# A change to a kernel

A Trainium2 kernel in raw Bass. Each change is traced through the code before it is run; then its result is given, and at the end why.

## The inputs

From the reference program:

~~~python
kernel_name = 'mk_vit_tower_d1_tok_img768_r4_859951'
~~~

The reference program's inputs, by name, type and shape:

~~~text
x: float32 [16, 3, 112, 112]
L0_tok_conv_w: float32 [192, 3, 16, 16]
L0_tok_conv_b: float32 [192]
L0_tok_pos_table: float32 [1024, 192]
L0_attn_W_Q: float32 [12, 192, 64]
L0_attn_b_Q: float32 [12, 64]
L0_attn_W_K: float32 [12, 192, 64]
L0_attn_b_K: float32 [12, 64]
L0_attn_W_V: float32 [12, 192, 64]
L0_attn_b_V: float32 [12, 64]
L0_attn_W_O: float32 [12, 64, 192]
L0_attn_b_O: float32 [192]
L0_ffn_gate_w: float32 [8, 192]
L0_ffn_w13: float32 [8, 1024, 192]
L0_ffn_w2: float32 [8, 192, 512]
L0_ffn_norm_w: float32 [8, 192]
~~~

## The kernel

This version passes the check below. Parts that the changes do not touch are left out, as marked.

~~~python
from contextlib import ExitStack
import numpy as np
import concourse.bass as bass
from concourse import mybir
IMAGES, CHANNELS, SIDE, PATCH = 16, 3, 112, 16
PER_SIDE = SIDE // PATCH
TOK = PER_SIDE * PER_SIDE
D = 192
DA, DR = 128, 64
HEADS, DH = 12, 64
QKV = HEADS * DH
HP = HEADS // 2
EXPERTS, TOPK, HID = 8, 2, 512
N = IMAGES * TOK
CAP = -(-5 * TOPK * N // (4 * EXPERTS))
GRID = 32
PT = 2 * TOK
PAIRS = IMAGES // 2
PH = 4
SLOT = 64
EVEN = TOK + 1
KC = CHANNELS * PATCH * PATCH // 128
STRIDE = 256
EROWS = (CAP + 1) // 2
EC = 2 * EROWS
JT = HID // 128
XW = D + 4
LAID = 112
PER = N // LAID
# ... lines 30 to 35 stand in the diff
    ALU, ACT, AX = mybir.AluOpType, mybir.ActivationFunctionType, mybir.AxisListType
    slots = nc.dram_tensor("slots", [EXPERTS * STRIDE, XW], f32, kind="Internal").ap()
    parts = nc.dram_tensor("parts", [TOPK * N + EXPERTS * STRIDE, D], f32, kind="Internal").ap()
    bases = nc.dram_tensor("bases", [N, D], f32, kind="Internal").ap()
    with ExitStack() as ctx:
        def sb(name, shape, dt=f32):
            return ctx.enter_context(nc.sbuf_tensor(name, shape, dt))
        def sem(name):
            return ctx.enter_context(nc.semaphore(name))
# ... lines 45 to 47 left out
        wos = sb("wos", [128, 2, HP, D], f32r)
        columns = sb("columns", [128, 128 + 3 * HP + 2 * EXPERTS + TOK])
        ident = columns[:, 0:128]
        bq, bk, bv = (columns[:, 128 + w * HP:128 + (w + 1) * HP] for w in range(3))
        gatew = columns[0:D // 2, 128 + 3 * HP:128 + 3 * HP + 2 * EXPERTS].rearrange("q (c e) -> q c e", c=2)
        mask = columns[:, 128 + 3 * HP + 2 * EXPERTS:]
        rowwise = sb("rowwise", [PT, 3 * D + TOPK * EXPERTS + TOPK * PAIRS])
        posb, convb, bo = (rowwise[:, w * D:(w + 1) * D] for w in range(3))
        eno = rowwise[:, 3 * D:3 * D + TOPK * EXPERTS].rearrange("q (k e) -> q k e", k=TOPK)
# ... lines 57 to 63 stand in the diff
        y = sb("y", [PT, 2, D])
        yA = sb("yA", [128, 2, PH, 128], f32r)
        yR = sb("yR", [128, PH, 128], f32r)
        qT = sb("qT", [128, HP, PH, 2, SLOT])
        kB = sb("kB", [128, HP, PH, 2, 2, TOK])
# ... lines 69 to 75 left out
        smax = sb("smax", [128, 2, HEADS])
        ssum = sb("ssum", [128, 2, HEADS])
        srec = sb("srec", [128, 2, HEADS])
        probT = sb("probT", [128, HEADS, 2, TOK])
# ... lines 80 to 95 stand in the diff
        oneh = sb("oneh", [PT, 2, TOPK, EXPERTS])
        both = sb("both", [PT, 2, EXPERTS], bf16)
        seen = sb("seen", [PT, EXPERTS], bf16)
        gap = sb("gap", [PT, 2])
        ratio = sb("ratio", [PT, 2])
        picked = sb("picked", [PT, TOPK, EXPERTS])
        place = sb("place", [PT, TOPK])
        far = sb("far", [PT, TOPK])
        first = sb("first", [PT, 2, TOPK])
        slotf = sb("slotf", [PT, TOPK])
        slot = sb("slot", [PT, PH, TOPK], u32)
        wsum = sb("wsum", [PT, 1])
        share = sb("share", [PT, 2, TOPK])
        csum = sb("csum", [PT, 1])
        base = sb("base", [PT, 2, D])
        W13 = 2 * HID
        RAW = 2 * W13 + 2
        raw13 = [raw[:, j * RAW:(j + 1) * RAW] for j in range(2)]
        wo = raw[:, 0:HP * D].rearrange("q (c d) -> q c d", c=HP)
        wsp = wqkv[:].rearrange("q w s c n -> q (w s c n)")[:, 0:8 * W13].rearrange("q (j s c n) -> q j s c n", j=2, s=2, c=2)
# ... lines 116 to 129 left out
        part = kflat[0:LAID, PER * D:3 * PER * D].rearrange("q (k n) -> q k n", k=TOPK)
        ps = ctx.enter_context(nc.psum_tensor("ps", [128, 8, 512], f32))
        ld_columns, ld_rowwise, ld_before, ld_wo, zeroed = (sem(x) for x in ("ld_columns", "ld_rowwise", "ld_before", "ld_wo", "zeroed"))
        ld_conv = [sem(f"ld_conv{j}") for j in range(2)]
        ld_x = [sem(f"ld_x{p}") for p in range(PH)]
        ld_qkv = [sem(f"ld_qkv{w}") for w in range(3)]
        ld_w = [sem(f"ld_w{j}") for j in range(2)]
        ld_d = [sem(f"ld_d{j}") for j in range(2)]
        ld_e = [sem(f"ld_e{j}") for j in range(2)]
# ... lines 139 to 152 stand in the diff
        scattered = [[sem(f"scattered{a}{k}") for k in range(TOPK)] for a in range(2)]
        based = [sem(f"based{a}") for a in range(2)]
        dve_seq, pool_seq = sem("dve_seq"), sem("pool_seq")
        et_done, gu_done, down_done = sem("et_done"), sem("gu_done"), sem("down_done")
        zehi_ready, zelo_ready, sg_ready, hT_ready = (sem(x) for x in ("zehi_ready", "zelo_ready", "sg_ready", "hT_ready"))
        ehi_ready, elo_ready, toke_ready, ye_ready = (sem(x) for x in ("ehi_ready", "elo_ready", "toke_ready", "ye_ready"))
        sent = [[sem(f"sent{j}{r}") for r in range(2)] for j in range(2)]
        ld_base = sem("ld_base")
        ld_part = [[sem(f"ld_part{k}{b}") for b in range(2)] for k in range(TOPK)]
        summed_ready, stored = sem("summed_ready"), sem("stored")
        CA = KC // 2
        FIRST, LAST = range(PH), range(PH, PAIRS)
        block = ctx.enter_context(nc.Block())
        def conv_bank(p):
            return PH + p if p < PH else 6
        def yt_bank(p):
            return p if p < PH else 7 if p < PAIRS - 2 else p % 2
        STEPS = range(-2, PAIRS + 2)
        def in_pairs(p):
            return 0 <= p < PAIRS
        def embedded(s):
            return (s + PH + 2,) if -2 <= s < 2 else ()
        @block.sync
        def _(sp):
            def load_w13(e, j):
                sp.dma_start(raw13[j], w13[e]).then_inc(ld_w[j], 16)
# ... lines 179 to 193 left out
            sp.dma_start(wo, w_o).then_inc(ld_wo, 16)
            for e in range(EXPERTS):
                sp.dma_start(slots[e * STRIDE:(e + 1) * STRIDE, :], blank[e * STRIDE:(e + 1) * STRIDE, :]).then_inc(zeroed, 16)
            sp.dma_start(parts[0:TOPK * N, :].rearrange("(q n) d -> q (n d)", q=LAID), zeros).then_inc(zeroed, 16)
# ... lines 198 to 202 left out
            sp.wait_ge(conv_done, PAIRS)
            for j in range(2):
                load_w2(j, j)
            for p in range(PAIRS):
                sp.wait_ge(base_ready, p + 1)
                sp.dma_start(bases[p * PT:(p + 1) * PT, :], base[:, p % 2, :]).then_inc(based[p % 2], 16)
            for a in range(2):
                for k in range(TOPK):
                    sp.wait_ge(scattered[a][k], 16 * PAIRS // 2)
            load_slots(0, 0)
            load_slots(1, 1)
            for a in range(2):
                sp.wait_ge(based[a], 16 * PAIRS // 2)
            sp.dma_start(acc, bases.rearrange("(q n) d -> q (n d)", q=LAID)).then_inc(ld_base, 16)
            for e in range(EXPERTS - 2):
                j = e % 2
                sp.wait_ge(elo_ready, e + 1)
# ... lines 220 to 239 left out
        def _(pe):
            mm = nc.tensor.matmul
            def conv(p):
                pe.wait_ge(ld_x[p % PH], 16 * (1 + p // PH))
# ... lines 244 to 250 stand in the diff
                    last = mm(ps[0:PT, conv_bank(p), 0:D], xp[:, p % PH, c, :], convw[:, c, :], start=(c == 0), stop=(c == KC - 1))
                last.then_inc(conv_done, 1)
            def transpose_y(p):
                bank = yt_bank(p)
                pe.wait_ge(y_ready, p + 1)
                if p == PH:
                    pe.wait_ge(h_ready, PH)
                    pe.wait_ge(bo_ready, 1)
                elif p == PH + 1:
                    pe.wait_ge(ylo_ready, p)
                elif p > PH:
                    pe.wait_ge(sm_ready, PH)
                nc.tensor.transpose(ps[:, bank, 0:PT], y[:, p % 2, 0:DA], ident[0:PT, 0:PT])
                nc.tensor.transpose(ps[0:DR, bank, 128:128 + PT], y[:, p % 2, DA:D], ident[0:PT, 0:PT]).then_inc(yt_done, 1)
            def values(p):
                pe.wait_ge(wlo_ready, 3)
                pe.wait_ge(ylo_ready, p + 1)
# ... lines 268 to 270 left out
                for j in range(2):
# ... lines 272 to 277 left out
                    last = mm(o, yR[:, q, :], wqkv[:, 2, 1, 1, c], start=False, stop=True)
                last.then_inc(v_done, 1)
            def queries_keys(half):
                pe.wait_ge(ylo_ready, PH * (half + 1))
                for n in range(2 * HP):
# ... lines 283 to 287 left out
                    if n >= 4:
                        if n - 4 < HP:
                            pe.wait_ge(q_ready, HP * half + n - 3)
                        else:
                            pe.wait_ge(k0_ready, HP * half + n - 3 - HP)
                            pe.wait_ge(k1_ready, HP * half + n - 3 - HP)
# ... lines 294 to 301 left out
                    mm(o, wqkv[:, w, 1, 1, c], tokens(yR[:]), start=False, stop=True).then_inc(qk_done, 1)
            def scores(p):
                if p >= 1:
                    pe.wait_ge(sm_ready, p)
                for hp in range(HP):
                    if p % PH == 0:
                        if hp == 0:
                            pe.wait_ge(q_ready, HP * (p // PH + 1))
                        for ready in (k0_ready, k1_ready):
                            pe.wait_ge(ready, HP * (p // PH) + max(hp + 1, 3))
                    for i in range(2):
                        last = mm(ps[SLOT * i:SLOT * (i + 1), hp // 3, (hp % 3) * PT:(hp % 3 + 1) * PT], qT[:, hp, p % PH, i, :],
                                  kB[:, hp, p % PH, i].rearrange("p a t -> p (a t)"), start=True, stop=True)
                last.then_inc(s_done, 1)
            def transpose_p(p):
                pe.wait_ge(p_ready, p + 1)
                pe.wait_ge(v_ready, p + 1)
                for hp in range(HP):
                    last = nc.tensor.transpose(ps[:, 2 + hp // 3, (hp % 3) * 128:(hp % 3 + 1) * 128],
                                               prob[:, p % 2, 2 * hp:2 * hp + 2].rearrange("p a t -> p (a t)"), ident[:])
                last.then_inc(pt_done, 1)
            def outputs(p):
# ... lines 324 to 326 left out
                for hp in range(HP):
                    for a in range(2):
                        hd = 2 * hp + a
                        last = mm(ps[DH * a:DH * (a + 1), 4 + hp // 3, (hp % 3) * PT:(hp % 3 + 1) * PT],
                                  v[:, p % PH, DH * hd:DH * (hd + 1)], probT[:, hd].rearrange("p i t -> p (i t)"), start=True, stop=True)
                last.then_inc(z_done, 1)
# ... lines 333 to 339 stand in the diff
                for c in range(HP):
                    mm(ps[0:PT, 6, 0:D], zs[:, p % 2, 0, c, :], wos[:, 0, c, :], start=(c == 0), stop=False)
# ... lines 342 to 359 stand in the diff
                if p >= 1:
                    pe.wait_ge(seen_ready, p)
                mm(ps[0:PT, 7, 264:264 + EXPERTS], earlier[:], both[:, p % 2, :], start=True, stop=False)
                mm(ps[0:PT, 7, 264:264 + EXPERTS], ones[:], seen[:], start=False, stop=True).then_inc(before_done, 1)
            def bias_values():
                pe.wait_ge(ld_wo, 16)
# ... lines 366 to 372 stand in the diff
                    mm(ps[:, bank, :], filler[:, 0:128], filler[:], start=True, stop=True)
            pe.wait_ge(filler_ready, 1)
            keep_busy(8, 0)
# ... lines 376 to 382 left out
            keep_busy(8, conv_bank(0))
            transpose_y(PH - 1)
            keep_busy(6, conv_bank(0))
# ... lines 386 to 388 left out
            for s in STEPS:
                if in_pairs(s):
                    transpose_p(s)
                if in_pairs(s + 2) and s != PH - 2:
# ... lines 393 to 400 stand in the diff
                    project(s - 1)
                if in_pairs(s - 2):
                    logits(s - 2)
                if in_pairs(s + 1) and s != 1:
                    values(s + 1)
                if s == -1:
                    bias_values()
                if s == PH - 2:
# ... lines 409 to 420 stand in the diff
            def transpose_x(e, j):
                for r in range(2):
                    c = r * EROWS
                    nc.tensor.transpose(ps[:, j, c:c + EROWS], xe[0:EROWS, j, r, 0:DA], ident[0:EROWS, 0:EROWS])
                    last = nc.tensor.transpose(ps[0:DR, j, EC + c:EC + c + EROWS], xe[0:EROWS, j, r, DA:D], ident[0:EROWS, 0:EROWS])
                last.then_inc(et_done, 1)
            def gate_up(e):
                j = e % 2
                pe.wait_ge(zehi_ready, e + 1)
                pe.wait_ge(elo_ready, e + 1)
                for jt in range(JT):
                    if e >= 1:
                        pe.wait_ge(hT_ready, JT * (e - 1) + jt + 1)
                    for u in range(2):
                        o = ps[:, 2 + jt, u * EC:(u + 1) * EC]
                        w = slice(u * HID + 128 * jt, u * HID + 128 * (jt + 1))
                        mm(o, wsp[:, j, 0, 0, w], zeA[:, j, 0, :], start=True, stop=False)
                        mm(o, wsp[:, j, 1, 0, w], zeA[:, j, 0, :], start=False, stop=False)
                        if jt == 0 and u == 0:
# ... lines 440 to 442 left out
                        last = mm(o, wsp[:, j, 1, 1, w], zeR[:, j, :], start=False, stop=True)
                    last.then_inc(gu_done, 1)
            def down(e):
# ... lines 446 to 448 left out
                for r in range(2):
                    if e >= 1:
                        pe.wait_ge(ye_ready, 2 * (e - 1) + r + 1)
                    for jt in range(JT):
                        last = mm(ps[0:EROWS, 6 + r, 0:D], hT[:, j, jt, r * EROWS:(r + 1) * EROWS], w2s[:, j, jt, :],
                                  start=(jt == 0), stop=(jt == JT - 1))
                    last.then_inc(down_done, 1)
# ... lines 456 to 469 left out
        def _(act):
            A = nc.scalar.activation
# ... lines 472 to 474 left out
            def y_hi(p):
# ... lines 476 to 478 left out
                A(yR[0:DR, q, :].rearrange("q (i s) -> q i s", i=2)[:, :, 0:TOK], ps[0:DR, bank, 128:128 + PT].rearrange("q (i t) -> q i t", i=2),
                  ACT.Copy).then_inc(yhi_ready, 1)
            def queries_keys(half, some):
                for n in some:
                    w, hp = n // HP, n % HP
                    act.wait_ge(qk_done, 2 * HP * half + n + 1)
                    o = ps[:, (0, 1, 4, 5)[n % 4], 0:2 * PH * EVEN].rearrange("p (s t) -> p s t", t=EVEN)
                    if w:
                        A(kB[0:DH, hp].rearrange("q p i a t -> q (p i) a t")[:, :, 0, :], o[0:DH, :, 0:TOK], ACT.Identity,
                          bias=bk[0:DH, hp:hp + 1]).then_inc(k0_ready, 1)
                    else:
                        A(qT[:, hp].rearrange("q a i s -> q (a i) s")[:, :, 0:TOK], o[:, :, 0:TOK], ACT.Identity,
                          bias=bq[:, hp:hp + 1]).then_inc(q_ready, 1)
            def split_qkv(w):
                act.wait_ge(ld_qkv[w], 16)
                A(wqkv[:, w, 0].rearrange("q c n -> q (c n)"), raw[:, 2 * QKV * w:2 * QKV * (w + 1)], ACT.Copy).then_inc(whi_ready, 1)
            def diagonal(p):
# ... lines 496 to 498 left out
                for i in range(2):
                    for a in range(2):
                        last = A(probT[SLOT * i:SLOT * i + TOK, a::2, i, :].rearrange("k (b h) t -> k b h t", b=2),
                                 ps[SLOT * a:SLOT * a + TOK, 2:4, 0:384].rearrange("k b (h q) -> k b h q", q=128)[:, :, :, SLOT * i:SLOT * i + TOK],
                                 ACT.Copy)
                last.then_inc(pt_ready, 1)
# ... lines 505 to 512 stand in the diff
                    act.wait_ge(pt_done, p - 1)
                A(prob[:, p % 2, :, 0:TOK], sm[:, p % 2], ACT.Exp).then_inc(exp_ready, 1)
            def values(p):
                act.wait_ge(v_done, p + 1)
                A(v[:, p % PH, :].rearrange("r (j n) -> r j n", j=2), ps[:, 2:4, 0:384], ACT.Copy).then_inc(v_ready, 1)
            def outputs(p):
                act.wait_ge(z_done, p + 1)
# ... lines 520 to 544 stand in the diff
            split_qkv(1)
            y_hi(1)
            y_hi(2)
# ... lines 548 to 552 left out
            queries_keys(0, range(HP))
            A(bvx[:], bv[:, :, None].to_broadcast([128, HP, PT]), ACT.Copy).then_inc(bvx_ready, 1)
            queries_keys(0, range(HP, 2 * HP))
            for s in STEPS:
                if in_pairs(s):
# ... lines 558 to 565 stand in the diff
                if in_pairs(s + 1):
                    values(s + 1)
                if s == -2:
                    act.wait_ge(ld_wo, 16)
                    A(wos[:, 0], wo, ACT.Copy).then_inc(wohi_ready, 1)
                if in_pairs(s + 2) and s != PH - 2:
                    exponentials(s + 2)
                if s == PH - 2:
                    y_hi(PAIRS - 1)
# ... lines 575 to 586 stand in the diff
                A(zeA[:, j, 0, :], ps[:, j, 0:EC], ACT.Copy, scale=raw13[j][:, 2 * W13:2 * W13 + 1])
                A(zeR[0:DR, j, :], ps[0:DR, j, EC:2 * EC], ACT.Copy, scale=raw13[j][0:DR, 2 * W13 + 1:2 * W13 + 2]).then_inc(zehi_ready, 1)
            def silu(e, jt):
                act.wait_ge(gu_done, JT * e + jt + 1)
                if e >= 1:
                    act.wait_ge(hT_ready, JT * (e - 1) + jt + 1)
                A(sg[:, jt, :], ps[:, 2 + jt, 0:EC], ACT.Silu).then_inc(sg_ready, 1)
            def weigh(e):
                j = e % 2
                act.wait_ge(toke_ready, e + 1)
                for r in range(2):
                    if e >= 2:
# ... lines 599 to 608 stand in the diff
                silu(0, jt)
            for e in range(EXPERTS):
                if e + 1 < EXPERTS:
# ... lines 612 to 620 stand in the diff
            for j in range(2):
                for r in range(2):
                    act.wait_ge(sent[j][r], 16 * EXPERTS // 2)
# ... lines 624 to 626 left out
        def _(pool):
            P = nc.gpsimd
            P.memset(filler[:], 0.0).then_inc(filler_ready, 1)
            P.memset(mhalf[:], -0.5)
            P.memset(yA[:].bitcast(f32), 0.0)
            P.memset(yR[:].bitcast(f32), 0.0).then_inc(y_zeroed, 1)
            P.memset(qT[:], 0.0)
# ... lines 634 to 639 stand in the diff
            def power(out_, tmp, in_, scale, eps):
                nonlocal n
# ... lines 642 to 652 stand in the diff
                P.tensor_tensor(h[:, p, :], h[:, p, :], bo[:], ALU.add).then_inc(hb_ready, 1)
            def shift(p):
                pool.wait_ge(smax_ready, p + 1)
                P.tensor_tensor(sm[:, p % 2], sm[:, p % 2], smax[:, p % 2, :, None].to_broadcast([128, HEADS, TOK]), ALU.subtract).then_inc(sx_ready, 1)
            def scatter(p):
                pool.wait_ge(row_ready, p + 1)
# ... lines 659 to 661 left out
                for k in range(TOPK):
                    P.indirect_dma_start(slots, bass.IndirectOffsetOnAxis(slot[:, p % PH, k:k + 1], 0), row[:, p % 2, k, :], None,
                                         bounds_check=EXPERTS * STRIDE - 1, oob_is_err=False).then_inc(scattered[p % 2][k], 16)
            for p in FIRST:
                norm(p)
            for s in STEPS:
                for p in embedded(s - 1):
                    norm(p)
                if in_pairs(s):
                    biased(s)
# ... lines 672 to 682 stand in the diff
                    scatter(s - 2)
                if s == PH - 2:
                    shift(s + 2)
            for e in range(EXPERTS):
                for r in range(2):
                    pool.wait_ge(toke_ready, e + 1)
                    pool.wait_ge(ye_ready, 2 * e + r + 1)
                    P.indirect_dma_start(parts, bass.IndirectOffsetOnAxis(toke[:, e, r:r + 1], 0), ye[0:EROWS, e % 2, r, :], None,
                                         bounds_check=TOPK * N + EXPERTS * STRIDE - 1, oob_is_err=True).then_inc(sent[e % 2][r], 16)
        @block.vector
        def _(dve):
            V = nc.vector
            n = 0
            def mark(ins):
                nonlocal n
                n += 1
                ins.then_inc(dve_seq, 1)
                return n
            def then(ins):
                dve.wait_ge(dve_seq, mark(ins))
            def embed(p):
                dve.wait_ge(conv_done, p + 1)
                V.tensor_tensor(h[:, p, :], ps[0:PT, conv_bank(p), 0:D], posb[:], ALU.add).then_inc(h_ready, 1)
# ... lines 706 to 708 left out
            def norm(p):
# ... lines 710 to 712 left out
                V.tensor_scalar(y[:, p % 2, :], h[:, p, :], mv[:, p % 2, 0:1], rstd[:, p % 2:p % 2 + 1], ALU.subtract, ALU.mult).then_inc(y_ready, 1)
            def y_lo(p):
# ... lines 715 to 719 left out
                V.tensor_tensor(two(yR[DR:128, q, :])[:, :, 0:TOK], two(ps[0:DR, bank, 128:128 + PT]), two(yR[0:DR, q, :].bitcast(f32))[:, :, 0:TOK],
                                ALU.subtract).then_inc(ylo_ready, 1)
            def keys(half, some):
                for hp in some:
                    m = HP + hp
                    dve.wait_ge(qk_done, 2 * HP * half + m + 1)
                    o = ps[DH:128, (0, 1, 4, 5)[m % 4], 0:2 * PH * EVEN].rearrange("q (s t) -> q s t", t=EVEN)
                    V.tensor_scalar(kB[DH:128, hp].rearrange("q p i a t -> q (p i) a t")[:, :, 1, :], o[:, :, 0:TOK], bk[DH:128, hp:hp + 1], None,
                                    ALU.add).then_inc(k1_ready, 1)
            def soften(p):
# ... lines 730 to 733 left out
                for b in range(2):
                    last = V.scalar_tensor_tensor(sm[:, a, 6 * b:6 * b + 6, :], ps[:, b, 0:3 * PT].rearrange("q (h t) -> q h t", t=TOK), DH ** -0.5,
                                                  mask[:, None, :].to_broadcast([128, 6, TOK]), ALU.mult, ALU.add)
                last.then_inc(sm_ready, 1)
                dve.wait_ge(sm_ready, p + 1)
                V.reduce_max(smax[:, a, :], sm[:, a], AX.X).then_inc(smax_ready, 1)
            def normalise(p):
# ... lines 741 to 743 left out
                then(V.reciprocal(srec[:, a, :], ssum[:, a, :]))
                V.tensor_tensor(prob[:, a, :, 0:TOK], prob[:, a, :, 0:TOK], srec[:, a, :, None].to_broadcast([128, HEADS, TOK]), ALU.mult).then_inc(p_ready, 1)
            def outputs_lo(p):
# ... lines 747 to 779 stand in the diff
                    V.tensor_scalar(first[:, a, :], topi[:, a, 0:TOPK], float(STRIDE), None, ALU.mult)
                    dve.wait_ge(dve_seq, onehot)
                    V.tensor_tensor(both[:, a, :], oneh[:, a, 0, :], oneh[:, a, 1, :], ALU.add).then_inc(both_ready, 1)
                    dve.wait_ge(ratio_ready, r + 1)
                    then(V.tensor_scalar(wsum[:], ratio[:, a:a + 1], 1.0, None, ALU.add))
                    then(V.reciprocal(share[:, a, 0:1], wsum[:]))
                    then(V.tensor_tensor(share[:, a, 1:2], share[:, a, 0:1], ratio[:, a:a + 1], ALU.mult))
            def place_and_normalise(r, z, p):
                a, q, b = r % 2, r % PH, p % 2
                if in_pairs(r):
                    dve.wait_ge(before_done, r + 1)
                    V.tensor_tensor(picked[:], oneh[:, a], ps[0:PT, 7, 264:264 + EXPERTS][:, None, :].to_broadcast([PT, TOPK, EXPERTS]), ALU.mult).then_inc(before_read, 1)
                if in_pairs(z):
                    outputs_lo(z)
                if in_pairs(r):
                    dve.wait_ge(before_read, r + 1)
                    placed = mark(V.reduce_sum(place[:], picked[:], AX.X))
                if in_pairs(p):
                    dve.wait_ge(exp_ready, p + 1)
                    summed = mark(V.reduce_sum(ssum[:, b, :], prob[:, b, :, 0:TOK], AX.X))
                if in_pairs(r):
                    dve.wait_ge(dve_seq, placed)
                    V.tensor_scalar(far[:], place[:], float(CAP), FAR, ALU.is_ge, ALU.mult)
                    slotted = mark(V.tensor_tensor(slotf[:], first[:, a, :], place[:], ALU.add))
                if in_pairs(p):
                    dve.wait_ge(dve_seq, summed)
                    inverse = mark(V.reciprocal(srec[:, b, :], ssum[:, b, :]))
                if in_pairs(r):
                    if r >= 2:
                        for k in range(TOPK):
                            dve.wait_ge(scattered[a][k], 16 * (r // 2))
                    weighted = mark(V.scalar_tensor_tensor(row[:, a, :, D], place[:], float(CAP), share[:, a, :], ALU.is_lt, ALU.mult))
                    dve.wait_ge(dve_seq, slotted)
                    V.tensor_tensor(slot[:, q, :], slotf[:], far[:], ALU.add).then_inc(slot_ready, 1)
                if in_pairs(p):
                    dve.wait_ge(dve_seq, inverse)
                    V.tensor_tensor(prob[:, b, :, 0:TOK], prob[:, b, :, 0:TOK], srec[:, b, :, None].to_broadcast([128, HEADS, TOK]), ALU.mult).then_inc(p_ready, 1)
# ... lines 817 to 825 stand in the diff
                if c:
                    last.then_inc(wlo_ready, 1)
            V.memset(kB[:], 0.0)
            V.memset(probT[:], 0.0).then_inc(kb_zeroed, 1)
            dve.wait_ge(ld_rowwise, 16)
            then(V.tensor_tensor(posb[:], posb[:], convb[:], ALU.add))
# ... lines 832 to 850 left out
            keys(0, range(HP))
            for s in STEPS:
                if in_pairs(s + 2) and s != PH - 2:
                    soften(s + 2)
                if s == -2:
                    dve.wait_ge(wohi_ready, 1)
                    V.tensor_tensor(wos[:, 1], wo, wos[:, 0].bitcast(f32), ALU.subtract).then_inc(wo_ready, 1)
                for p in embedded(s - 1):
                    norm(p)
                if s == PH - 1:
# ... lines 861 to 886 stand in the diff
                V.tensor_copy(cwe[:, e, :], xe[0:EROWS, j, :, D])
                V.tensor_copy(toke[:, e, :], xe[0:EROWS, j, :, D + 1]).then_inc(toke_ready, 1)
                dve.wait_ge(zehi_ready, e + 1)
                V.scalar_tensor_tensor(zeA[:, j, 1, :], ps[:, j, 0:EC], raw13[j][:, 2 * W13:2 * W13 + 1], zeA[:, j, 0, :].bitcast(f32), ALU.mult, ALU.subtract)
                V.scalar_tensor_tensor(zeR[DR:128, j, :], ps[0:DR, j, EC:2 * EC], raw13[j][0:DR, 2 * W13 + 1:2 * W13 + 2], zeR[0:DR, j, :].bitcast(f32),
                                       ALU.mult, ALU.subtract).then_inc(zelo_ready, 1)
# ... lines 893 to 901 stand in the diff
                gated(0, jt)
            for e in range(EXPERTS - 1):
                for jt in range(JT):
                    gated(e + 1, jt)
                    if e + 2 < EXPERTS and jt < 2:
                        split_lo(e + 2, jt)
# ... lines 908 to 910 left out
            for b, (lo, hi) in enumerate(HALVES):
                dve.wait_ge(ld_part[0][b], 16)
                then(V.tensor_tensor(acc[:, lo:hi], acc[:, lo:hi], part[:, 0, lo:hi], ALU.add))
                dve.wait_ge(ld_part[1][b], 16)
                V.tensor_tensor(acc[:, lo:hi], acc[:, lo:hi], part[:, 1, lo:hi], ALU.add).then_inc(summed_ready, 1)
def kernel(x, L0_tok_conv_w, L0_tok_conv_b, L0_tok_pos_table, L0_attn_W_Q, L0_attn_b_Q, L0_attn_W_K, L0_attn_b_K,
# ... lines 917 to 919 left out
    A = np.asarray
    px = A(x).reshape(PAIRS, 2, CHANNELS, PER_SIDE, PATCH, PER_SIDE, PATCH).transpose(0, 2, 4, 6, 1, 3, 5)
# ... lines 922 to 964 left out
~~~

## The check

Each version is built for the chip and then run in the instruction-level simulator with its race detector on. The run must end, and the outputs must be finite and agree with the reference within bounds. A version can fail by a data race, a semaphore race, a deadlock, NaN or inf, wrong values, a read of memory that it has not written, or a refusal by the build. The simulator fills memory that was never written with NaN and refuses most reads of bytes that still belong to an earlier tile.

## Change 1, to the kernel above

~~~diff
--- before.py
+++ after.py
@@ -30,6 +30,7 @@
 HALVES = ((0, 4 * D), (4 * D, PER * D))
 FAR = float(1 << 20)
 LN_EPS, RMS_EPS = 1e-5, 1e-6
+RMS_GAIN, RMS_BIAS = 1.0 + RMS_EPS / 4, LN_EPS * RMS_EPS / 4
 IGNORE = -100000.0
 def vit_block(nc, patches, conv_w, w_qkv, w_o, w13, w2, by_column, by_row, before, blank, zeros, out):
     f32, f32r, bf16, u32 = mybir.dt.float32, mybir.dt.float32r, mybir.dt.bfloat16, mybir.dt.uint32
@@ -57,7 +58,9 @@
         tno = rowwise[:, 3 * D + TOPK * EXPERTS:].rearrange("q (p k) -> q p k", k=TOPK)
         earlier = sb("earlier", [PT, PT], bf16)
         ones = sb("ones", [PT, PT], bf16)
-        mhalf = sb("mhalf", [PT, 1])
+        mhalf = sb("mhalf", [PT, 2])
+        mean = sb("mean", [D // 2, D // 2])
+        gatec = sb("gatec", [D // 2, 2, EXPERTS])
         filler = sb("filler", [128, 512], bf16)
         xp = sb("xp", [128, PH, KC, PT])
         h = sb("h", [PT, PAIRS, D])
@@ -80,16 +83,13 @@
         zs = sb("zs", [128, 2, 2, HP, PT], f32r)
         bvx = sb("bvx", [128, HP, PT])
         h2 = sb("h2", [PT, PH, D])
-        y2 = sb("y2", [PT, PH, D])
-        y2T = sb("y2T", [D // 2, 2, PT])
-        sq = sb("sq", [PT, D])
-        ssq = sb("ssq", [PT, 2])
-        msq = sb("msq", [PT, 2])
-        rrms = sb("rrms", [PT, 2])
+        h2T = sb("h2T", [D // 2, 2, PT])
         stats2 = sb("stats2", [PT, 2, 6])
         mv2 = sb("mv2", [PT, 2, 2])
-        ve2 = sb("ve2", [PT, 2])
-        rstd2 = sb("rstd2", [PT, 2])
+        ve2 = sb("ve2", [PT, 2, 2])
+        scale2 = sb("scale2", [PT, PH, 2])
+        shift2 = sb("shift2", [PT, PH, 2])
+        bscale = sb("bscale", [PT, PH, 2])
         row = sb("row", [PT, 2, TOPK, XW])
         top = sb("top", [PT, 2, 8])
         topi = sb("topi", [PT, 2, 8], u32)
@@ -139,14 +139,14 @@
         y_zeroed, all_zeroed, kb_zeroed, filler_ready = (sem(x) for x in ("y_zeroed", "all_zeroed", "kb_zeroed", "filler_ready"))
         conv_done, yt_done, v_done, qk_done = (sem(x) for x in ("conv_done", "yt_done", "v_done", "qk_done"))
         s_done, pt_done, z_done, wo_done = (sem(x) for x in ("s_done", "pt_done", "z_done", "wo_done"))
-        y2t_done, lg_done, before_done = (sem(x) for x in ("y2t_done", "lg_done", "before_done"))
+        h2t_done, lg_done, before_done = (sem(x) for x in ("h2t_done", "lg_done", "before_done"))
         h_ready, mv_ready, rstd_ready, y_ready, hb_ready = (sem(x) for x in ("h_ready", "mv_ready", "rstd_ready", "y_ready", "hb_ready"))
         yhi_ready, ylo_ready, v_ready, q_ready = (sem(x) for x in ("yhi_ready", "ylo_ready", "v_ready", "q_ready"))
         k0_ready, k1_ready, whi_ready, wlo_ready = (sem(x) for x in ("k0_ready", "k1_ready", "whi_ready", "wlo_ready"))
         sm_ready, smax_ready, sx_ready, exp_ready, p_ready = (sem(x) for x in ("sm_ready", "smax_ready", "sx_ready", "exp_ready", "p_ready"))
         pt_ready, zhi_ready, z_ready, wohi_ready, wo_ready = (sem(x) for x in ("pt_ready", "zhi_ready", "z_ready", "wohi_ready", "wo_ready"))
-        h2_ready, mv2_ready, rstd2_ready, y2_ready = (sem(x) for x in ("h2_ready", "mv2_ready", "rstd2_ready", "y2_ready"))
-        y2T_ready, ssq_ready, rrms_ready, row_ready = (sem(x) for x in ("y2T_ready", "ssq_ready", "rrms_ready", "row_ready"))
+        h2_ready, mv2_ready, scale2_ready, index_ready = (sem(x) for x in ("h2_ready", "mv2_ready", "scale2_ready", "index_ready"))
+        h2T_ready, row_ready, bscale_ready = (sem(x) for x in ("h2T_ready", "row_ready", "bscale_ready"))
         bvx_ready, bo_done, bo_ready = (sem(x) for x in ("bvx_ready", "bo_done", "bo_ready"))
         both_ready, gap_ready, ratio_ready = (sem(x) for x in ("both_ready", "gap_ready", "ratio_ready"))
         before_read, slot_ready, seen_ready, base_ready = (sem(x) for x in ("before_read", "slot_ready", "seen_ready", "base_ready"))
@@ -244,7 +244,7 @@
                 if p >= PH:
                     pe.wait_ge(h_ready, p)
                 if p == PAIRS - 1:
-                    pe.wait_ge(h2_ready, 1)
+                    pe.wait_ge(h2T_ready, 1)
                 for c in range(KC):
                     if p == 0 and c % CA == 0:
                         pe.wait_ge(ld_conv[c // CA], 16)
@@ -333,7 +333,7 @@
             def project(p):
                 pe.wait_ge(z_ready, p + 1)
                 if p >= 1:
-                    pe.wait_ge(h2_ready, p)
+                    pe.wait_ge(h2T_ready, p)
                 pe.wait_ge(h_ready, PAIRS - 1 if p == 0 else PAIRS)
                 if p == 0:
                     pe.wait_ge(wo_ready, 1)
@@ -342,18 +342,19 @@
                     mm(ps[0:PT, 6, 0:D], zs[:, p % 2, 0, c, :], wos[:, 1, c, :], start=False, stop=False)
                     last = mm(ps[0:PT, 6, 0:D], zs[:, p % 2, 1, c, :], wos[:, 0, c, :], start=False, stop=(c == HP - 1))
                 last.then_inc(wo_done, 1)
-            def transpose_y2(p):
-                pe.wait_ge(y2_ready, p + 1)
-                pe.wait_ge(ylo_ready, PH + 2)
+            def transpose_h2(p):
+                pe.wait_ge(h2_ready, p + 1)
+                for c in range(2):
+                    last = nc.tensor.transpose(ps[0:D // 2, 6, 256 + c * PT:256 + (c + 1) * PT], h2[:, p % PH, c * D // 2:(c + 1) * D // 2], ident[0:PT, 0:PT])
+                last.then_inc(h2t_done, 1)
+            def logits(p):
+                pe.wait_ge(h2T_ready, p + 1)
                 if p >= 1:
                     pe.wait_ge(before_read, p)
+                else:
+                    pe.wait_ge(ylo_ready, PH + 2)
                 for c in range(2):
-                    last = nc.tensor.transpose(ps[0:D // 2, 7, c * PT:(c + 1) * PT], y2[:, p % PH, c * D // 2:(c + 1) * D // 2], ident[0:PT, 0:PT])
-                last.then_inc(y2t_done, 1)
-            def logits(p):
-                pe.wait_ge(y2T_ready, p + 1)
-                for c in range(2):
-                    last = mm(ps[0:PT, 7, 256:256 + EXPERTS], y2T[:, c, :], gatew[:, c, :], start=(c == 0), stop=(c == 1))
+                    last = mm(ps[0:PT, 7, 256:256 + EXPERTS], h2T[:, c, :], gatec[:, c, :], start=(c == 0), stop=(c == 1))
                 last.then_inc(lg_done, 1)
             def count_before(p):
                 pe.wait_ge(both_ready, p + 1)
@@ -366,7 +367,9 @@
                 pe.wait_ge(bvx_ready, 1)
                 pe.wait_ge(h_ready, PH)
                 for c in range(HP):
-                    last = mm(ps[0:PT, 7, 0:D], bvx[:, c, :], wo[:, c, :], start=(c == 0), stop=(c == HP - 1))
+                    mm(ps[0:PT, 7, 0:D], bvx[:, c, :], wo[:, c, :], start=(c == 0), stop=(c == HP - 1))
+                for c in range(2):
+                    last = mm(ps[0:D // 2, 7, 256:256 + EXPERTS], mean[:], gatew[:, c, :], start=(c == 0), stop=(c == 1))
                 last.then_inc(bo_done, 1)
             def keep_busy(n, bank):
                 for _ in range(n):
@@ -393,8 +396,6 @@
                     scores(s + 2)
                 if s in (0, 1, 2):
                     transpose_y(PH + s)
-                if in_pairs(s - 2):
-                    transpose_y2(s - 2)
                 if s == 1:
                     values(s + 1)
                 if in_pairs(s - 1):
@@ -409,12 +410,14 @@
                     transpose_y(PAIRS - 1)
                 if in_pairs(s):
                     outputs(s)
+                if in_pairs(s - 1):
+                    transpose_h2(s - 1)
                 if in_pairs(s - 2):
                     count_before(s - 2)
                 for p in embedded(s):
                     conv(p)
                 if s >= PAIRS - 1:
-                    keep_busy((6, 4, 28)[s - PAIRS + 1], 3)
+                    keep_busy((6, 4, 22)[s - PAIRS + 1], 3)
                 if s == PH - 2:
                     queries_keys(1)
                     scores(s + 2)
@@ -505,8 +508,9 @@
             def weigh_second(p):
                 act.wait_ge(gap_ready, p + 1)
                 if p >= 2:
-                    act.wait_ge(base_ready, p - 1)
-                A(ratio[:, p % 2:p % 2 + 1], gap[:, p % 2:p % 2 + 1], ACT.Exp).then_inc(ratio_ready, 1)
+                    act.wait_ge(bscale_ready, p - 1)
+                act.wait_ge(scale2_ready, p + 1)
+                A(ratio[:, p % 2:p % 2 + 1], gap[:, p % 2:p % 2 + 1], ACT.Exp, scale=scale2[:, p % PH, 0:1]).then_inc(ratio_ready, 1)
             def exponentials(p):
                 act.wait_ge(sx_ready, p + 1)
                 if p >= 2:
@@ -520,25 +524,31 @@
                 if p >= 2:
                     act.wait_ge(wo_done, p - 1)
                 A(zs[:, p % 2, 0].rearrange("q (b h) t -> q b (h t)", b=2), ps[:, 4:6, 0:3 * PT], ACT.Copy).then_inc(zhi_ready, 1)
-            def squares(p):
-                act.wait_ge(y2_ready, p + 1)
-                if p >= 2:
-                    act.wait_ge(rrms_ready, p - 1)
-                A(sq[:], y2[:, p % PH, :], ACT.Square, accum_out=ssq[:, p % 2:p % 2 + 1]).then_inc(ssq_ready, 1)
             def rows(p):
-                act.wait_ge(rrms_ready, p + 1)
+                act.wait_ge(scale2_ready, p + 1)
                 if p == 0:
                     act.wait_ge(ld_rowwise, 16)
                 if p >= 2:
                     for k in range(TOPK):
                         act.wait_ge(scattered[p % 2][k], 16 * (p // 2))
-                A(row[:, p % 2, :, 0:D], y2[:, p % PH, None, :].to_broadcast([PT, TOPK, D]), ACT.Copy, scale=rrms[:, p % 2:p % 2 + 1])
+                A(row[:, p % 2, :, 0:D], h2[:, p % PH, None, :].to_broadcast([PT, TOPK, D]), ACT.Identity, scale=scale2[:, p % PH, 1:2],
+                  bias=shift2[:, p % PH, 1:2])
                 A(row[:, p % 2, :, D + 1:D + 2], tno[:, p, :, None], ACT.Copy).then_inc(row_ready, 1)
-            def transposed_y2(p):
-                act.wait_ge(y2t_done, p + 1)
+            def transposed_h2(p):
+                act.wait_ge(h2t_done, p + 1)
                 if p >= 1:
                     act.wait_ge(lg_done, p)
-                A(y2T[:], ps[0:D // 2, 7, 0:2 * PT].rearrange("q (c t) -> q c t", c=2), ACT.Copy).then_inc(y2T_ready, 1)
+                A(h2T[:], ps[0:D // 2, 6, 256:256 + 2 * PT].rearrange("q (c t) -> q c t", c=2), ACT.Copy).then_inc(h2T_ready, 1)
+            def bases_of(p):
+                act.wait_ge(bscale_ready, p + 1)
+                if p >= 2:
+                    act.wait_ge(based[p % 2], 16 * (p // 2))
+                A(base[:, p % 2, :], h2[:, p % PH, :], ACT.Identity, scale=bscale[:, p % PH, 0:1], bias=bscale[:, p % PH, 1:2]).then_inc(base_ready, 1)
+            def split_hi(e, c):
+                j = e % 2
+                if c == 0:
+                    act.wait_ge(ld_w[j], 16 * (e // 2 + 1))
+                A(wsp[:, j, 0, c, :], raw13[j][:, c * W13:(c + 1) * W13], ACT.Copy).then_inc(ehi_ready, 1)
             split_qkv(0)
             act.wait_ge(y_zeroed, 1)
             y_hi(0)
@@ -558,8 +568,9 @@
                     diagonal(s)
                 if s in (0, 1, 2):
                     y_hi(PH + s)
+                if in_pairs(s - 3):
+                    bases_of(s - 3)
                 if in_pairs(s - 2):
-                    transposed_y2(s - 2)
                     rows(s - 2)
                 if in_pairs(s - 2):
                     weigh_second(s - 2)
@@ -575,12 +586,13 @@
                 if in_pairs(s):
                     outputs(s)
                 if in_pairs(s - 1):
-                    squares(s - 1)
+                    transposed_h2(s - 1)
+                if s in (PAIRS - 2, PAIRS - 1):
+                    for c in range(2):
+                        split_hi(s - PAIRS + 2, c)
                 if s == PH - 2:
                     queries_keys(1, range(2 * HP))
                     exponentials(s + 2)
-            def split_hi(j, c):
-                A(wsp[:, j, 0, c, :], raw13[j][:, c * W13:(c + 1) * W13], ACT.Copy).then_inc(ehi_ready, 1)
             def x_hi(e):
                 j = e % 2
                 act.wait_ge(et_done, e + 1)
@@ -599,10 +611,7 @@
                         act.wait_ge(sent[j][r], 16 * (e // 2))
                     act.wait_ge(down_done, 2 * e + r + 1)
                     A(ye[0:EROWS, j, r, :], ps[0:EROWS, 6 + r, 0:D], ACT.Copy, scale=cwe[:, e, r:r + 1]).then_inc(ye_ready, 1)
-            for j in range(2):
-                act.wait_ge(ld_w[j], 16)
-                for c in range(2):
-                    split_hi(j, c)
+            bases_of(PAIRS - 1)
             for e in range(2):
                 x_hi(e)
             for jt in range(JT):
@@ -612,9 +621,7 @@
                     for jt in range(JT):
                         silu(e + 1, jt)
                         if e + 2 < EXPERTS and jt < 2:
-                            if jt == 0:
-                                act.wait_ge(ld_w[e % 2], 16 * (e // 2 + 2))
-                            split_hi(e % 2, jt)
+                            split_hi(e + 2, jt)
                 if e + 2 < EXPERTS:
                     x_hi(e + 2)
                 weigh(e)
@@ -634,6 +641,7 @@
             P.memset(prob[:], 0.0)
             P.memset(row[:], 0.0)
             P.memset(ones[:], 1.0)
+            P.memset(mean[:], 1.0 / D)
             P.memset(seen[:], 0.0).then_inc(all_zeroed, 1)
             pool.wait_ge(all_zeroed, 1)
             n = 0
@@ -642,11 +650,23 @@
                 P.tensor_scalar(tmp, in_, scale, eps, ALU.mult, ALU.add).then_inc(pool_seq, 1)
                 n += 1
                 pool.wait_ge(pool_seq, n)
-                return P.tensor_tensor(out_, tmp, mhalf[:], ALU.pow)
+                return P.tensor_tensor(out_, tmp, mhalf[:, 0:1], ALU.pow)
             def norm(p):
                 a = slice(p % 2, p % 2 + 1)
                 pool.wait_ge(mv_ready, p + 1)
                 power(rstd[:, a], ve[:, a], mv[:, p % 2, 1:2], 1.0, LN_EPS).then_inc(rstd_ready, 1)
+            def scales2(p):
+                nonlocal n
+                a, q = p % 2, p % PH
+                pool.wait_ge(mv2_ready, p + 1)
+                P.tensor_scalar(ve2[:, a, 0:1], mv2[:, a, 1:2], 1.0, LN_EPS, ALU.mult, ALU.add).then_inc(pool_seq, 1)
+                P.tensor_scalar(ve2[:, a, 1:2], mv2[:, a, 1:2], RMS_GAIN, RMS_BIAS, ALU.mult, ALU.add).then_inc(pool_seq, 1)
+                P.tensor_scalar(shift2[:, q, 0:1], mv2[:, a, 0:1], -1.0, 0.0, ALU.mult, ALU.add).then_inc(pool_seq, 1)
+                pool.wait_ge(pool_seq, n + 3)
+                P.tensor_tensor(scale2[:, q, :], ve2[:, a, :], mhalf[:], ALU.pow).then_inc(pool_seq, 1)
+                n += 4
+                pool.wait_ge(pool_seq, n)
+                P.tensor_tensor(shift2[:, q, 1:2], shift2[:, q, 0:1], scale2[:, q, 1:2], ALU.mult).then_inc(scale2_ready, 1)
             def biased(p):
                 pool.wait_ge(y_ready, p + 1)
                 pool.wait_ge(bo_ready, 1)
@@ -672,11 +692,7 @@
                 if in_pairs(s + 2) and s != PH - 2:
                     shift(s + 2)
                 if in_pairs(s - 1):
-                    a = slice((s - 1) % 2, (s - 1) % 2 + 1)
-                    pool.wait_ge(mv2_ready, s)
-                    power(rstd2[:, a], ve2[:, a], mv2[:, (s - 1) % 2, 1:2], 1.0, LN_EPS).then_inc(rstd2_ready, 1)
-                    pool.wait_ge(ssq_ready, s)
-                    power(rrms[:, a], msq[:, a], ssq[:, a], 1.0 / D, RMS_EPS / 4).then_inc(rrms_ready, 1)
+                    scales2(s - 1)
                 if in_pairs(s - 2):
                     pool.wait_ge(before_done, s - 1)
                     P.tensor_tensor(seen[:], seen[:], both[:, s % 2, :], ALU.add).then_inc(seen_ready, 1)
@@ -747,33 +763,34 @@
                 dve.wait_ge(zhi_ready, p + 1)
                 V.tensor_tensor(zs[:, p % 2, 1].rearrange("q (b h) t -> q b (h t)", b=2), ps[:, 4:6, 0:3 * PT],
                                 zs[:, p % 2, 0].rearrange("q (b h) t -> q b (h t)", b=2).bitcast(f32), ALU.subtract).then_inc(z_ready, 1)
-            def norm2(p):
-                dve.wait_ge(rstd2_ready, p + 1)
-                V.tensor_scalar(y2[:, p % PH, :], h2[:, p % PH, :], mv2[:, p % 2, 0:1], rstd2[:, p % 2:p % 2 + 1], ALU.subtract, ALU.mult).then_inc(y2_ready, 1)
             def residual_and_choose(p, r):
                 a = r % 2
                 lg = ps[0:PT, 7, 256:256 + EXPERTS]
                 if in_pairs(p):
                     dve.wait_ge(wo_done, p + 1)
                     dve.wait_ge(hb_ready, p + 1)
+                    if p >= PH:
+                        dve.wait_ge(base_ready, p - PH + 1)
                     V.tensor_tensor(h2[:, p % PH, :], ps[0:PT, 6, 0:D], h[:, p, :], ALU.add).then_inc(h2_ready, 1)
                 if in_pairs(r):
                     dve.wait_ge(lg_done, r + 1)
                     largest = mark(V.max(top[:, a, :], lg))
                 if in_pairs(p):
                     dve.wait_ge(h2_ready, p + 1)
+                    if p >= 2:
+                        dve.wait_ge(scale2_ready, p - 1)
                     moments = mark(V.bn_stats(stats2[:, p % 2, :], h2[:, p % PH, :]))
                 if in_pairs(r):
                     dve.wait_ge(dve_seq, largest)
                     if r >= 2:
                         dve.wait_ge(ratio_ready, r - 1)
                     V.tensor_tensor(gap[:, a:a + 1], top[:, a, 1:2], top[:, a, 0:1], ALU.subtract).then_inc(gap_ready, 1)
-                    indices = mark(V.max_index(topi[:, a, :], top[:, a, :], lg))
+                    V.max_index(topi[:, a, :], top[:, a, :], lg).then_inc(index_ready, 1)
                 if in_pairs(p):
                     dve.wait_ge(dve_seq, moments)
                     V.bn_aggr(mv2[:, p % 2, :], stats2[:, p % 2, :]).then_inc(mv2_ready, 1)
                 if in_pairs(r):
-                    dve.wait_ge(dve_seq, indices)
+                    dve.wait_ge(index_ready, r + 1)
                     if r >= 2:
                         dve.wait_ge(seen_ready, r - 1)
                     onehot = mark(V.tensor_tensor(oneh[:, a], eno[:], topi[:, a, 0:TOPK, None].to_broadcast([PT, TOPK, EXPERTS]), ALU.is_equal))
@@ -817,9 +834,15 @@
                 if in_pairs(r):
                     dve.wait_ge(dve_seq, weighted)
                     then(V.reduce_sum(csum[:], row[:, a, :, D], AX.X))
-                    if r >= 2:
-                        dve.wait_ge(based[a], 16 * (r // 2))
-                    V.scalar_tensor_tensor(base[:, a, :], y2[:, q, :], csum[:], h2[:, q, :], ALU.mult, ALU.add).then_inc(base_ready, 1)
+                    dve.wait_ge(scale2_ready, r + 1)
+                    V.tensor_scalar(bscale[:, q, 0:1], csum[:], scale2[:, q, 0:1], 1.0, ALU.mult, ALU.add)
+                    V.scalar_tensor_tensor(bscale[:, q, 1:2], csum[:], scale2[:, q, 0:1], shift2[:, q, 0:1], ALU.mult, ALU.mult).then_inc(bscale_ready, 1)
+            def split_lo(e, half):
+                j = e % 2
+                dve.wait_ge(ehi_ready, 2 * e + half + 1)
+                last = V.tensor_tensor(wsp[:, j, 1, half, :], raw13[j][:, half * W13:(half + 1) * W13], wsp[:, j, 0, half, :].bitcast(f32), ALU.subtract)
+                if half:
+                    last.then_inc(elo_ready, 1)
             def split_qkv(w, c):
                 dve.wait_ge(whi_ready, w + 1)
                 last = V.tensor_tensor(wqkv[:, w, 1, c, :], raw[:, (2 * w + c) * QKV:(2 * w + c + 1) * QKV], wqkv[:, w, 0, c, :].bitcast(f32), ALU.subtract)
@@ -861,26 +884,21 @@
                     normalise(PH)
                 if s == -1:
                     dve.wait_ge(bo_done, 1)
-                    V.tensor_tensor(bo[:], ps[0:PT, 7, 0:D], bo[:], ALU.add).then_inc(bo_ready, 1)
+                    V.tensor_tensor(bo[:], ps[0:PT, 7, 0:D], bo[:], ALU.add)
+                    V.tensor_tensor(gatec[:], gatew, ps[0:D // 2, 7, None, 256:256 + EXPERTS].to_broadcast([D // 2, 2, EXPERTS]), ALU.subtract).then_inc(bo_ready, 1)
                 if s in (0, 1, 2):
                     y_lo(PH + s)
                 residual_and_choose(s - 1, s - 2)
-                if in_pairs(s - 1):
-                    norm2(s - 1)
                 if s == PH - 2:
                     y_lo(PAIRS - 1)
                 place_and_normalise(s - 2, s, s + 2 if s != PH - 2 else PAIRS)
                 for p in embedded(s):
                     embed(p)
+                if s in (PAIRS - 2, PAIRS - 1):
+                    split_lo(0, s - PAIRS + 2)
                 if s == PH - 2:
                     keys(1, range(HP))
                     soften(s + 2)
-            def split_lo(e, half):
-                j = e % 2
-                dve.wait_ge(ehi_ready, 2 * e + half + 1)
-                last = V.tensor_tensor(wsp[:, j, 1, half, :], raw13[j][:, half * W13:(half + 1) * W13], wsp[:, j, 0, half, :].bitcast(f32), ALU.subtract)
-                if half:
-                    last.then_inc(elo_ready, 1)
             def x_lo(e):
                 j = e % 2
                 dve.wait_ge(ld_e[j], 16 * (e // 2 + 1))
@@ -893,9 +911,11 @@
             def gated(e, jt):
                 dve.wait_ge(sg_ready, JT * e + jt + 1)
                 V.tensor_tensor(hT[:, e % 2, jt, :], sg[:, jt, :], ps[:, 2 + jt, EC:2 * EC], ALU.mult).then_inc(hT_ready, 1)
-            for e in range(2):
-                for half in range(2):
-                    split_lo(e, half)
+            dve.wait_ge(v_done, PAIRS)
+            for k in range(TOPK):
+                dve.wait_ge(scattered[1][k], 16 * PAIRS // 2)
+            for half in range(2):
+                split_lo(1, half)
             for e in range(2):
                 x_lo(e)
             for jt in range(JT):
~~~

### Trace

1. Hunks in order.
- Constants `RMS_GAIN`, `RMS_BIAS`.
- `mhalf` becomes [98,2]; `mean` [96,96] and `gatec` [96,2,8] are new.
- `y2`, `y2T`, `sq`, `ssq`, `msq`, `rrms`, `rstd2` go; `h2T`, `scale2`, `shift2`, `bscale` come (the last three with 4 slots).
- Semaphores are renamed; `index_ready`, `scale2_ready`, `bscale_ready` are new.
- PE: `conv(7)` and `project` wait on `h2T_ready`; `transpose_h2` uses bank 6 columns 256:452; `logits` takes `gatec`; `bias_values` adds a matmul in bank 7 columns 256:264; the last filler count drops.
- ACT: `weigh_second` scales; `rows`, `transposed_h2`, `bases_of` are new or changed; `split_hi` moves to s=6,7.
- Pool: `mean` memset, `scales2`.
- DVE: `norm2` goes; `gatec`, `bscale` come; `split_lo(0)` moves to s=6,7; waits stand before `split_lo(1)`.

2. Algebra. With R=RMS_EPS/4, the old factor is (v+L)^-½·(v/(v+L)+R)^-½ = (v(1+R)+LR)^-½. That is `RMS_GAIN`, `RMS_BIAS`. `scale2[...,0]` is rstd and `scale2[...,1]` is the product. `rows` gives h2·s1 − mean·s1. `bscale` gives 1+csum·rstd and csum·rstd·(−mean), so `bases_of` equals csum·y2+h2. Logits from the centred gate lack rstd; it is positive, so the top two hold, and `ACT.Exp, scale=scale2[:, p % PH, 0:1]` restores it for the gap. The formulas agree.

3. `mean`: is it written before PE reads it? `P.memset(mean[:], 1.0 / D)` precedes the `seen` memset that increments `all_zeroed`; each Pool core finishes its share in order. Pool waits for that before `norm`, then `rstd_ready`, DVE `y_ready`, and PE's `pe.wait_ge(y_ready, p + 1)` in `transpose_y`, printed before `bias_values`. Two accumulating matmuls of 1/192 over 96 rows each put the full column mean on 96 partitions.

4. Bank 7 in `bias_values`. The second group's `start` clears the bits of the bank, but group one (0:192) is finished, and only bits are cleared. DVE waits `bo_done`, then writes `bo` and `gatec`; only the second increments `bo_ready`. VectorE is strict FIFO, as the Trainium skill's PSUM page says, and no perf mode reorders completion, so the later increment covers `bo`. `transpose_y(4)` in bank 7 waits `bo_ready` 1, which also orders PE's later read of `gatec`. One input of the subtract is PSUM, one SBUF: legal.

5. Does bank 6 collide? At s=1 PE runs `project(0)` (after `h_ready` 7, so embed(6) has read), `outputs(1)`, `transpose_h2(0)` after `h2_ready` 1 (DVE's read of 0:192 over), then `conv(7)` after `h2T_ready` 1 (ACT's read over). `project(1)` at s=2 waits `h2T_ready` 1 and `h_ready` 8. In general `project(p)` waits `h2T_ready` p, which follows `h2_ready` p. DVE's next bank 6 read waits `wo_done` or `conv_done`, both after ACT's read. Neither pair of engines meets there.

6. Does the new `conv(7)` wait make a cycle? ACT at s=1 passes `values(2)`, `exponentials(3)` and `outputs(1)` before `transposed_h2(0)`. These need PE's scores(3), values(2) and outputs(1), all issued before `conv(7)`; Pool's `shift(3)` needs soften(3), first in DVE's step. DVE waits for `conv_done` 8 only in embed(7) at the end of the step. No cycle.

7. Bank 7 and `h2T`. `logits(0)` waits `ylo_ready` 6, so pairs 4 and 5 have left bank 7. `logits(p)` then waits `before_read` p, after DVE's max, max_index and picked reads of p−1. `count_before` waits `both_ready`, which follows `dve.wait_ge(index_ready, r + 1)`. `transposed_h2(p)` waits `lg_done` p before overwriting `h2T`; at step s that is `logits(s-2)`, ahead of `outputs(s)` on PE. Closed.

8. Are rings overwritten early? `h2` slot p%4: DVE waits `base_ready` p−3, thus `bases_of(p-4)`, and ACT's `rows(p-4)` precedes it; PE's transpose was finished before `scores` of that pair were chosen. For p=4 at s=5 the wait is 1, incremented by ACT at s=3. `scale2`/`shift2` for p=4 follow `mv2_ready` 5, after that same wait, so DVE's `bscale(0)` and ACT's reads are past. `mv2` two slots: `scale2_ready` p−1 covers pair p−2. `ratio`: `bscale_ready` p−1 follows DVE's use by `share`. `base`: `based[p % 2]` at 16·(p//2) covers p−2.

9. `scales2` counts: three increments, wait n+3, pow increments, n+=4, wait n, then the last product. All operands are SBUF; [98,2] shapes match. In `bscale`, `csum` is waited by `then`, and `scale2_ready` r+1 precedes use. ACT's bias operands are used with Identity.

10. Moved splits. `wsp` j=0 spans flat 0:4096 of `wqkv` (Q 0:3072, K from 3072), j=1 hi 4096:6144 (K), j=1 lo 6144:8192 (V). `values` still reads V at s=6. `split_hi(0)` at s=6 and `split_hi(1)` at s=7 touch Q and K only, last read by `queries_keys(1)` at s=2; ACT waited `qk_done` 24 there, and DVE's `keys(1)` did too. Does `split_lo(1)` overwrite V early? `dve.wait_ge(v_done, PAIRS)` closes it.

11. Counts and loads. `ehi_ready` runs 1..4 as (0,0),(0,1),(1,0),(1,1), matching 2e+half+1. For e=2 the `ld_w` wait is 32, as the old e//2+2 at e=0. `scattered[1]` ends at 4·16=64, the value waited. SP's first `load_w13` calls are in lines left out; they are printed around or before the `conv_done` wait if there, and what they wait for is not shown. `elo_ready` 1 now comes at s=7, after `outputs_lo(7)` in the same DVE step, so gate_up's banks 4 and 5 are still free of DVE.

12. Tail. `bases_of(s-3)` covers pairs 0..6 in the loop and `bases_of(PAIRS - 1)` adds 7, so SP's `base_ready` 8 is met. ACT's `bscale_ready` 8 comes from DVE at s=9. SBUF shrinks: `y2` alone frees 3072 bytes per partition, `mean` takes 384.

13. Step 8 worded PE's read of the `h2` slot loosely; the order is through `h2t_done` and `base_ready` (ACT's `transposed_h2(p-4)` waits `h2t_done`, earlier on ACT than `bases_of(p-4)`).

14. Weighing: no fault was followed to a failure. The riskiest access is the early overwrite of `wqkv`, closed for V by `dve.wait_ge(v_done, PAIRS)`; next is bank 6, closed by `pe.wait_ge(h2T_ready, p)`. The unseen SP load lines leave a small remainder. The forecast is a pass.

Verdict before the run: it passes the check (chance of passing: 85 in 100).

### Result

The version passed the check. It also gave the right result on a Trainium2 chip.

## Why change 1 passed

A near version failed with a data race:

~~~text
PsumBankConflict: PSUM bank conflict (core 0): Activation READ(ps) and the earlier PE WRITE(ps) both use PSUM bank 7, partitions 0-31, and nothing orders them: the earlier instruction is PE instruction #340 and engine Activation is only synchronized with PE instructions through #338.
Prior Instruction I-613 :  PE Matmult out=[dt.float32@ps_set+3848:[[4096, 98], [1, 8]]] in=[dt.bfloat16@seen_set:[[8, 98], [1, 8]], dt.bfloat16@ones_set:[[98, 98], [1, 98]]] start_tensor_calc=False stop_tensor_calc=True tile_size=(128, 128) tile_position=(0, 0)  update:S[before_done]++1
[cut]
~~~

From that version to this one:

~~~diff
--- before.py
+++ after.py
@@ -166,6 +166,4 @@
         def conv_bank(p):
             return PH + p if p < PH else 6
-        def h2t_bank(p):
-            return 7 if p < PAIRS - 1 else 2
         def yt_bank(p):
             return p if p < PH else 7 if p < PAIRS - 2 else p % 2
@@ -247,5 +245,5 @@
                     pe.wait_ge(h_ready, p)
                 if p == PAIRS - 1:
-                    pe.wait_ge(h2_ready, 1)
+                    pe.wait_ge(h2T_ready, 1)
                 for c in range(KC):
                     if p == 0 and c % CA == 0:
@@ -336,5 +334,5 @@
                 pe.wait_ge(z_ready, p + 1)
                 if p >= 1:
-                    pe.wait_ge(h2_ready, p)
+                    pe.wait_ge(h2T_ready, p)
                 pe.wait_ge(h_ready, PAIRS - 1 if p == 0 else PAIRS)
                 if p == 0:
@@ -347,10 +345,6 @@
             def transpose_h2(p):
                 pe.wait_ge(h2_ready, p + 1)
-                pe.wait_ge(ylo_ready, PH + 2)
-                if 1 <= p < PAIRS - 1:
-                    pe.wait_ge(before_read, p - 1)
-                    pe.wait_ge(index_ready, p)
                 for c in range(2):
-                    last = nc.tensor.transpose(ps[0:D // 2, h2t_bank(p), c * PT:(c + 1) * PT], h2[:, p % PH, c * D // 2:(c + 1) * D // 2], ident[0:PT, 0:PT])
+                    last = nc.tensor.transpose(ps[0:D // 2, 6, 256 + c * PT:256 + (c + 1) * PT], h2[:, p % PH, c * D // 2:(c + 1) * D // 2], ident[0:PT, 0:PT])
                 last.then_inc(h2t_done, 1)
             def logits(p):
@@ -358,4 +352,6 @@
                 if p >= 1:
                     pe.wait_ge(before_read, p)
+                else:
+                    pe.wait_ge(ylo_ready, PH + 2)
                 for c in range(2):
                     last = mm(ps[0:PT, 7, 256:256 + EXPERTS], h2T[:, c, :], gatec[:, c, :], start=(c == 0), stop=(c == 1))
@@ -543,5 +539,5 @@
                 if p >= 1:
                     act.wait_ge(lg_done, p)
-                A(h2T[:], ps[0:D // 2, h2t_bank(p), 0:2 * PT].rearrange("q (c t) -> q c t", c=2), ACT.Copy).then_inc(h2T_ready, 1)
+                A(h2T[:], ps[0:D // 2, 6, 256:256 + 2 * PT].rearrange("q (c t) -> q c t", c=2), ACT.Copy).then_inc(h2T_ready, 1)
             def bases_of(p):
                 act.wait_ge(bscale_ready, p + 1)
~~~

The easiest place to break was the bank that takes the h2 transposes. On PE, `transpose_h2(s - 1)` is followed at once by `count_before(s - 2)`, which writes bank 7 from column 264. ACT waits for `h2t_done` and, after the first pair, `lg_done`, both incremented by PE work issued before that matmul, so nothing orders its read of the transpose against that later matmul.

The near version put the transpose of every pair but the last in bank 7 (`return 7 if p < PAIRS - 1 else 2`). Its message names the `before_done` matmul: offset 3848 is 7·512 + 264. ACT was synchronized only through PE #338, and that matmul is #340. The ACT side is likely the `h2T` copy; the message does not name its instruction. Different columns do not help. The Trainium skill's PSUM page decides by bank and 32-partition quadrant, and the message names bank 7, partitions 0-31.

The passing version sends the transpose to `ps[0:D // 2, 6, 256 + c * PT:256 + (c + 1) * PT]`, and ACT reads it there, so `count_before` is in another bank. Of bank 6's own later PE writers, `project` is held back by `pe.wait_ge(h2T_ready, p)` and `conv(7)` by `pe.wait_ge(h2T_ready, 1)`, both after ACT's read. The old `h2_ready` waits covered only DVE's read of the projection.

The trace in hindsight. The forecast was right. Step 5 decided it: it ran bank 6 through `project(0)`, `transpose_h2(0)`, `conv(7)` and `project(1)` and closed ACT's read with the `h2T_ready` waits. Step 7 covers other bank 7 users, but no step names the pair that broke the near version, ACT's read against `count_before`. Step 14 ranks bank 6 only second.

Step 8's loose wording on `h2` is mended in step 13. Step 3 relies on the left-out waits at the head of DVE's `norm`, step 11 on left-out SP loads; step 4's "no perf mode reorders completion" is a guess. The result finds no fault from these in the simulator, and the chip run gave the right result.

To carry over. When a change moves a PE result to another PSUM bank, list every later PE write to that bank in the 32-partition quadrants that are read, other columns included, and check that each is ordered before or after the other engine's read; a wait on the producing matmul does not cover matmuls issued behind it.
